# A change to a kernel

A Trainium2 kernel in raw Bass. Each change is traced through the code before it is run; then its result is given, and at the end why.

## The inputs

The reference program's inputs, by name, type and shape:

~~~text
L0_attn_X: float32 [2, 1024, 128]
L0_attn_Wq: float32 [16, 128, 128]
L0_attn_bq: float32 [16, 128]
L0_attn_Wk: float32 [16, 128, 128]
L0_attn_bk: float32 [16, 128]
L0_attn_Wv: float32 [16, 128, 64]
L0_attn_bv: float32 [16, 64]
L0_attn_Wo: float32 [1024, 128]
L0_attn_bo: float32 [128]
L0_attn_gamma: float32 [128]
L0_attn_beta: float32 [128]
L0_attn_lam: float32 []
L0_ffn_index_b: int32 [256]
L0_ffn_index_t: int32 [256]
L0_ffn_sw1: float32 [64, 128]
L0_ffn_sb1: float32 [64]
L0_ffn_sw2: float32 [64, 128]
L0_ffn_sb2: float32 [64]
L0_ffn_sw3: float32 [128, 64]
L0_ffn_sb3: float32 [128]
L0_ffn_s_ln_g: float32 [64]
L0_ffn_s_ln_b: float32 [64]
L0_ffn_sg_w: float32 [1, 128]
L0_ffn_sg_b: float32 [1]
L0_ffn_eg_w: float32 [8, 128]
L0_ffn_eg_b: float32 [8]
L0_ffn_exp_bias: float32 [8]
L0_ffn_ew1: float32 [8, 64, 128]
L0_ffn_eb1: float32 [8, 64]
L0_ffn_ew2: float32 [8, 64, 128]
L0_ffn_eb2: float32 [8, 64]
L0_ffn_ew3: float32 [8, 128, 64]
L0_ffn_eb3: float32 [8, 128]
L0_ffn_sel_ln_g: float32 [64]
L0_ffn_sel_ln_b: float32 [64]
L1_attn_wq_w: float32 [128, 128]
L1_attn_wq_b: float32 [128]
L1_attn_wk_w: float32 [128, 128]
L1_attn_wk_b: float32 [128]
L1_attn_wv_w: float32 [128, 128]
L1_attn_wv_b: float32 [128]
L1_attn_wo_w: float32 [128, 128]
L1_attn_wo_b: float32 [128]
L1_ffn_W_r: float32 [128, 128]
L1_ffn_W_k: float32 [128, 128]
L1_ffn_W_v: float32 [128, 128]
L1_ffn_mu_r: float32 [128]
L1_ffn_mu_k: float32 [128]
~~~

## The kernel

This version passes the check below. Parts that the changes do not touch are left out, as marked.

~~~python
import concourse.bass as bass
from concourse import mybir
from contextlib import ExitStack
F32 = mybir.dt.float32
F16 = mybir.dt.float16
I32 = mybir.dt.int32
ALU = mybir.AluOpType
ACT = mybir.ActivationFunctionType
AX = mybir.AxisListType
B, T, E = 2, 1024, 128
NT = T // 128
TT = B * NT
N = B * T
HF = 512
H0, D0 = 16, 64
H1, D1 = 16, 8
G1 = 4
NX, HE = 8, 64
M = 256
# ... lines 20 to 23 left out
MASKED = -60000.0
def two_layers(nc, a, out):
    ctx = ExitStack()
    with ctx:
        def sb(name, shape, dt=F32):
            return ctx.enter_context(nc.sbuf_tensor(name, shape, dt))
        def sem(name):
            return ctx.enter_context(nc.semaphore(name))
        PS = ctx.enter_context(nc.psum_tensor("PS", [128, 8, 512], F32))
        OT, MISC = PS[:, 6, :], PS[:, 7, :]
        TRB = PS[:, 6, :]
        x = sb("x", [128, TT, E])
        xT = sb("xT", [128, N])
        t1 = sb("t1", [128, TT, E])
        t2 = sb("t2", [128, TT, E])
        t3 = sb("t3", [128, TT, E])
        yT = sb("yT", [128, N])
        ering = sb("ering", [128, 8, 2, HF])
        eflat = ering[:, :, :, :].rearrange("p a b c -> p (a b c)")
        acc = sb("acc", [128, 2, 2, HF])
        region = sb("region", [128, 24576], F16)
# ... lines 45 to 53 left out
        ident = sb("ident", [128, 128])
        ident16 = sb("ident16", [128, 128], F16)
        ones = sb("ones", [128, 64])
        sel = sb("sel", [128, 5, 9])
        wt = sb("wt", [128, 8, 128])
        SW12T, WQT, WKT, WVT, WOT, WRT, WCT, WVV = range(8)
# ... lines 60 to 74 left out
        wvb_b = sb("wvb_b", [128, E])
        eb9 = sb("eb9", [NX + 1, E])
        cols = sb("cols", [128, 16])
        BO, WOB, MUR, MUK, SLG, SLB, LAM, ZERO, PIDX, OMR, OMK, SEG, SEB = range(13)
        ib_b = sb("ib_b", [128, 2, M], I32)
        icol = sb("icol", [128, 2, 2], I32)
# ... lines 81 to 85 left out
        cts = sb("cts", [8, HF], F16)
        st6 = sb("st6", [128, TT + 2, 6])
        mv = sb("mv", [128, TT + 2, 2])
# ... lines 89 to 92 left out
        rstd = sb("rstd", [128, TT + 2])
        nb = sb("nb", [128, TT])
# ... lines 95 to 104 stand in the diff
        mrow = sb("mrow", [1, N], F16)
        kmask = sb("kmask", [128, TT])
        va = sb("va", [128, TT, E])
        gt = sb("gt", [128, 2, 48])
        def flat(t):
            return t[:, :, :].rearrange("p a b -> p (a b)")
        def r16(lo, n):
            return region[:, lo:lo + n]
# ... lines 113 to 123 left out
        rawf = r16(16384, 8192).bitcast(F32)
        G2 = eflat[:, 4096:8192].rearrange("p (k n) -> p k n", n=N)
        yn = acc[:, :, :, :].rearrange("p b s (k c) -> p (b s k) c", c=E)
        lower, upper = r16(0, 8192).bitcast(F32), r16(8192, 8192).bitcast(F32)
# ... lines 128 to 130 left out
        zsT = upper[:, 0:1024].rearrange("p (i m) -> p i m", m=M)
        zmT = upper[0:HE, 1024:1280]
        SH, SHh = [upper[:, 1280 + 1024 * i:2304 + 1024 * i].rearrange("p (i h) -> p i h", h=HE) for i in range(2)]
        SE = flat(t3)[:, 0:1024].rearrange("p (i h) -> p i h", h=HE)
        xm = yc[:, 0:M]
        ohT = on[0:NX + 1, 0:M]
        F = osb[:, 0:M].rearrange("p (k c) -> p k c", k=2)
# ... lines 138 to 148 stand in the diff
        s_ld_b = sem("s_ld_b")
        s_ld_l0 = sem("s_ld_l0")
# ... lines 151 to 192 left out
        s_yt_mm = sem("s_yt_mm")
# ... lines 194 to 203 left out
        s_iota_ok = sem("s_iota_ok")
# ... lines 205 to 207 left out
        s_wm_ok = sem("s_wm_ok")
# ... lines 209 to 211 left out
        s_x3_act = sem("s_x3_act")
        s_gm_ok = sem("s_gm_ok")
        s_g2_ok = sem("s_g2_ok")
        s_one_ok = sem("s_one_ok")
# ... lines 216 to 230 left out
        s_x3_ok = sem("s_x3_ok")
        s_x3t_mm = sem("s_x3t_mm")
        s_x3t_ev = sem("s_x3t_ev")
        s_b1_ok = sem("s_b1_ok")
# ... lines 235 to 251 stand in the diff
        s_max1 = sem("s_max1")
        s_maxed1 = sem("s_maxed1")
# ... lines 254 to 258 left out
        s_c_dma1 = [sem(f"s_c_dma1{i}") for i in range(2)]
# ... lines 260 to 292 left out
            def link(ins):
                count[0] += 1
                ins.then_inc(done, 1)
                eng.wait_ge(done, count[0])
# ... lines 297 to 319 left out
        def _(sp):
# ... lines 321 to 383 left out
            def spread_r(n, half):
# ... lines 385 to 391 left out
                sp.dma_start(RB[n % 2][64 * half:64 * half + 64, :],
                             scr[half:half + 1, :].to_broadcast([64, HF])).then_inc(s_rb_dma[n % 2][half], 16)
# ... lines 394 to 398 left out
            for n in range(-1, last0 + 1):
# ... lines 400 to 421 left out
                if n == -1:
                    sp.dma_start(bv_b[:, :], a["L0_attn_bv"].rearrange("h (o d) -> o (h d)", o=1).to_broadcast([128, H0 * D0])).then_inc(s_ld_l0, 16)
                    load_rest()
# ... lines 425 to 450 stand in the diff
                    sp.dma_start(rc[32 * j:32 * j + 32, 0, :],
                                 osb[32 * j + 8:32 * j + 9, :].rearrange("o (p c) -> o p c", c=16)).then_inc(s_sum_dma1, 16)
            def sums_back1(hf):
# ... lines 454 to 458 left out
                for j in range(4):
                    sp.dma_start(rcp[32 * j:32 * j + 32, :], scr1[j * HF:j * HF + HF].rearrange(
                        "(o q) -> o q", o=1).to_broadcast([32, HF])).then_inc(s_rcp_dma1, 16)
            for n in range(-1, last1 + 1):
# ... lines 463 to 469 left out
                    sums_out1(2 * n)
                if n + 1 < last1:
# ... lines 472 to 477 stand in the diff
                    sp.wait_ge(s_o_ok, i + 1)
                else:
                    sp.wait_ge(s_o3_ok, 1)
                sp.dma_start(ov[:, 4 * i:4 * i + 4, :], t3[:, 4 * i:4 * i + 4, :]).then_inc(s_out_dma, 16)
            sp.wait_ge(s_out_dma, 64)
        @block.gpsimd
        def _(pool):
            P = nc.gpsimd
# ... lines 486 to 490 left out
            P.memset(ones[:, :], 1.0).then_inc(s_ones_ok, 1)
            def scale_q(h):
# ... lines 493 to 495 left out
                P.tensor_scalar(wq_s[:, :], wq_raw[:, :], SCALE0, 1.0, ALU.mult, ALU.mult).then_inc(s_wqs_ok, 1)
            def subtract(n, s):
                q = 8 * n + s
                e1, e2 = E1[s % 4], E2[s % 4]
                pool.wait_ge(s_rho_ok, q + 1)
# ... lines 501 to 515 stand in the diff
                if (n, s) == (1, 2):
                    link(P.tensor_scalar(fcol[:, :], fc[:, 0, :], float(T), 1.0, ALU.mult, ALU.mult))
                    P.tensor_tensor(fcol[:, :], fcol[:, :], fc[:, 1, :], ALU.add).then_inc(s_idx_ok, 1)
                    pool.wait_ge(s_idx_ok, 1)
                if (n, s) == (1, 3):
                    P.memset(cols[:, ZERO:ZERO + 1], 0.0)
                    link(P.iota(cols[:, PIDX:PIDX + 1], [[0, 1]], base=0, channel_multiplier=1,
                                allow_small_or_imprecise_dtypes=True))
                    pool.wait_ge(s_xt_mm, 4)
# ... lines 525 to 545 stand in the diff
                    link(P.memset(sel[:, :, :], 0.0))
                    for e in range(2):
                        r = slice(HE * e, HE * e + HE)
# ... lines 549 to 565 stand in the diff
                if n == 3 and 1 <= s < 5:
                    pool.wait_ge(s_xn_ok, TT)
                    at = slice(4 * s - 4, 4 * s)
                    P.tensor_tensor(x[:, at, :], x[:, at, :], bet_b[:, :].unsqueeze(1).to_broadcast([128, 4, E]),
                                    ALU.add).then_inc(s_xb_ok, 1)
            scale_q(0)
            for n in range(last0):
                h, b = divmod(n, 2)
                for s in range(8):
                    subtract(n, s)
# ... lines 576 to 581 stand in the diff
                    pool.wait_ge(s_pv1, 30 * (n - 1))
                pool.wait_ge(s_v1_ev, 1)
                P.tensor_copy(vst[:, b, :, :, 0:8], va[:, b * NT:b * NT + NT, 32 * g:32 * g + 32].rearrange(
                    "p k (j d) -> p k j d", j=4)).then_inc(s_stv_ok, 1)
            def weigh1(hf):
# ... lines 587 to 589 left out
                P.tensor_tensor(on[:, :], osb[:, :], rcp[:, :], ALU.mult).then_inc(s_on1_ok, 1)
            def parts1(hf):
# ... lines 592 to 596 left out
                P.tensor_copy(c4[:, :, 0, :], cmv).then_inc(s_chi1, 1)
                pool.wait_ge(s_chi1, hf + 1)
                P.tensor_tensor(c4[:, :, 1, :], cmv, c4[:, :, 0, :], ALU.subtract).then_inc(s_c_ok1, 1)
            def add_out1(hf):
                n, qh = divmod(hf, 2)
# ... lines 602 to 605 left out
                P.tensor_tensor(yT[:, at], yT[:, at], yc[:, :], ALU.add).then_inc(s_y1_ok, 1)
# ... lines 607 to 626 left out
        def _(act):
            A = nc.scalar
# ... lines 629 to 653 left out
            def exponent(n, s, p):
# ... lines 655 to 659 left out
                A.activation((E1, E2)[p][s % 4], PS[:, bank:bank + 2, :].rearrange("p a b -> p (a b)"), ACT.Exp,
                             bias=nmx[:, 2 * s + p:2 * s + p + 1], scale=1.0,
# ... lines 662 to 670 left out
            def high_k(m, part):
# ... lines 672 to 674 left out
                A.activation(KT[m % 2][:, part, 0, :], PS[:, 2, :] if (m, part) == (0, 1) else MISC, ACT.Identity,
                             bias=bqk[:, m // 2, 1 + part:2 + part]).then_inc(s_khi_ok, 1)
# ... lines 677 to 713 left out
            CT16 = MISC.bitcast(F16)[:, 0:HF]
            def shifted(dst, src, lo, done):
# ... lines 716 to 724 stand in the diff
            def keep_z(i):
                act.wait_ge(s_zt_mm, i + 1)
                A.activation(yT[0:64, 512 * i:512 * i + 512], PS[0:64, 2 + i % 2, :], ACT.Identity,
                             scale=cols[0:64, SLG:SLG + 1], bias=cols[0:64, SLB:SLB + 1]).then_inc(s_zt_ev, 1)
            def gate(k):
                act.wait_ge(s_act_a, k)
            for b in range(2):
                lo = NT * b
                root(lo, lo + NT)
# ... lines 734 to 753 stand in the diff
            keep_x2(3)
            act.wait_ge(s_gate_a, 1)
            A.activation(gt[:, :, 0:9], gt[:, :, 0:9], ACT.Sigmoid).then_inc(s_gate_b, 1)
            act.wait_ge(s_gate_a, 2)
            A.activation(gt[:, :, 36:37], gt[:, :, 35:36], ACT.Sigmoid).then_inc(s_gate_b, 1)
            act.wait_ge(s_act_a, 2)
            A.activation(ME[:, :, :, :].rearrange("p k e h -> p (k e h)"), MH[:, :, :, :].rearrange(
                "p k e h -> p (k e h)"), ACT.Sigmoid).then_inc(s_act_b, 1)
            act.wait_ge(s_act_a, 3)
            A.activation(SE[:, NT:TT, :], SH[:, NT:TT, :], ACT.Sigmoid).then_inc(s_act_b, 1)
# ... lines 764 to 771 stand in the diff
                act.wait_ge(s_zst_mm, i + 1)
                A.activation(zsT[:, 2 * i:2 * i + 2, :].rearrange("p i m -> p (i m)"), PS[:, 4 + i, :], ACT.Identity,
                             scale=cols[:, SEG:SEG + 1], bias=0.0).then_inc(s_zst_ev, 1)
            act.wait_ge(s_zst_mm, 3)
            A.activation(zmT, PS[0:HE, 2, 0:M], ACT.Identity, scale=cols[0:HE, SLG:SLG + 1],
                         bias=0.0).then_inc(s_zst_ev, 1)
            act.wait_ge(s_eo_mm, 1)
# ... lines 779 to 800 stand in the diff
                    act.wait_ge(s_on1_ok, hf)
                A.activation(osb[:, :], OT, ACT.Copy).then_inc(s_os1_ok, 1)
# ... lines 803 to 809 stand in the diff
                if hf < 4:
                    A.activation(yT[:, hf * HF:hf * HF + HF], MISC, ACT.Identity,
                                 bias=cols[:, WOB:WOB + 1]).then_inc(s_yc1_ok, 1)
# ... lines 813 to 815 left out
                A.activation(yc[:, :], MISC, ACT.Copy).then_inc(s_yc1_ok, 1)
# ... lines 817 to 820 left out
            for n in range(-1, last1 + 1):
                for t in range(32):
# ... lines 823 to 826 left out
                    if 0 <= n < last1:
# ... lines 828 to 832 left out
                        A.activation(ering[:, c % 8, :, :], PS[:, at:at + 2, :], ACT.Exp,
                                     scale=SCALE1).then_inc(s_exps1, 1)
# ... lines 835 to 848 left out
        def _(dve):
            V = nc.vector
            link = chained(dve, s_dve_chain)
            A3 = lambda ap, n: ap.unsqueeze(1).to_broadcast([128, n, ap.shape[1]])
            B3 = lambda ap, w: ap.unsqueeze(2).to_broadcast([128, ap.shape[1], w])
            def stats(tile, lo=0, hi=TT):
                for i in range(lo, hi):
                    ins = V.bn_stats(st6[:, i, :], tile(i))
                link(ins)
                for i in range(lo, hi):
                    ins = V.bn_aggr(mv[:, i, :], st6[:, i, :])
# ... lines 860 to 882 left out
            def last_tiles(dst, src, lo):
                for i in range(lo + NT // 2, lo + NT):
                    ins = V.tensor_scalar(dst[:, i, :], src(i), mv[:, i, 0:1], rstd[:, i:i + 1], ALU.subtract, ALU.mult)
                return ins
            def weights_of_rows():
                dve.wait_ge(s_idx_ok, 1)
                for k in range(2):
                    ins = V.tensor_scalar(yc[:, k * M:k * M + M], fb[:, :], fcol[:, k:k + 1], None, ALU.is_equal)
                link(ins)
                link(V.reduce_sum(wm[:, :], yc[:, :].rearrange("p (k m) -> p k m", k=2), AX.X))
                V.reciprocal(wm[:, :], wm[:, :]).then_inc(s_wm_ok, 1)
            def constants():
# ... lines 895 to 905 stand in the diff
            def maximum(n, s, p):
                u = 16 * n + 2 * s + p
                bank = ring(2 * s + p)
                dve.wait_ge(s_fill, u + 1)
                V.tensor_reduce(nmx[:, 2 * s + p:2 * s + p + 1], PS[:, bank:bank + 2, :].rearrange("p a b -> p (a b)"),
                                AX.X, ALU.max, negate=True).then_inc(s_max, 1)
# ... lines 912 to 918 left out
            def low_k(m, part):
                dve.wait_ge(s_khi_ok, 2 * m + part + 1)
                V.scalar_tensor_tensor(out=KT[m % 2][:, part, 1, :],
                                       in0=PS[:, 2, :] if (m, part) == (0, 1) else MISC, scalar=bqk[:, m // 2, 1 + part:2 + part],
                                       in1=KT[m % 2][:, part, 0, :], op0=ALU.add, op1=ALU.subtract).then_inc(s_klo_ok, 1)
            def low_q(m):
                dve.wait_ge(s_qhi_ok, m + 1)
                V.scalar_tensor_tensor(out=QT[m % 2][:, 1, :], in0=PS[:, Q_PAIR:Q_PAIR + 2, :].rearrange("p a b -> p (a b)"),
                                       scalar=bqk[:, m // 2, 0:1], in1=QT[m % 2][:, 0, :], op0=ALU.add,
                                       op1=ALU.subtract).then_inc(s_qlo_ok, 1)
# ... lines 929 to 1088 left out
            V.tensor_tensor(MHh[:, :, NX, :], sm[:, :, 64:128], A3(sb12_b[:, 64:128], 2), ALU.add).then_inc(s_m_ev, 1)
# ... lines 1090 to 1104 left out
            V.tensor_tensor(me, me, B3(rstd[:, :], HE), ALU.mult).then_inc(s_zs_ok, 1)
# ... lines 1106 to 1113 left out
            for b in range(2):
                dve.wait_ge(s_sc_mm, b + 1)
                link(add_sum(b, 1))
                moments(lambda i: x[:, i, :], NT * b, NT * b + NT)
                shift(NT * b, NT * b + NT)
# ... lines 1119 to 1143 stand in the diff
                    dve.wait_ge(s_c_ok1, hf)
                V.reduce_max(cm[:, :], mxp[:, hf % 2, :].rearrange("p (a h) -> p a h", h=2),
                             AX.X).then_inc(s_cmax1, 1)
# ... lines 1147 to 1151 left out
            def norm4(j):
# ... lines 1153 to 1157 left out
                for i in range(4 * j, 4 * j + 4):
                    ins = V.tensor_scalar(t1[:, i, :], x[:, i, :], mv[:, i, 0:1], rstd[:, i:i + 1], ALU.subtract,
                                          ALU.mult)
                ins.then_inc(s_x4_ok, 1)
            def mix(j):
# ... lines 1163 to 1168 left out
                for mu, om, dst, done in ((MUK, OMK, flat(t3), s_xk_ok), (MUR, OMR, flat(va), s_xr_ok)):
                    link(V.tensor_scalar(dst[:, lo:hi], xT[:, lo:hi], cols[:, mu:mu + 1], None, ALU.mult))
                    V.scalar_tensor_tensor(out=dst[:, first:hi], in0=xT[:, first - 1:hi - 1], scalar=cols[:, om:om + 1],
                                           in1=dst[:, first:hi], op0=ALU.mult, op1=ALU.add).then_inc(done, 1)
            def square(j):
# ... lines 1174 to 1176 left out
                V.tensor_tensor(yT[:, at], yT[:, at], yT[:, at], ALU.mult).then_inc(s_k2_ok, 1)
            def open_o(j):
# ... lines 1179 to 1181 left out
                ins = V.tensor_tensor(t3[:, at, :], t1[:, at, :], PS[:, BO4[j], :].rearrange("p (i c) -> p i c", c=128),
                                      ALU.mult)
                if j < 3:
                    ins.then_inc(s_om_ok, 1)
                    return
                link(ins)
                V.tensor_tensor(t3[:, at, :], t3[:, at, :], x[:, at, :], ALU.add).then_inc(s_o3_ok, 1)
            for n in range(-1, last1 + 1):
                for t in range(32):
                    qh, v = divmod(t, 16)
                    qt, kh, hp = v // 4, (v // 2) % 2, v % 2
                    if n + 1 < last1:
                        c = 32 * (n + 1) + t
# ... lines 1195 to 1201 stand in the diff
                    if t == 16 and n + 1 < last1:
                        row_max1(2 * (n + 1))
# ... lines 1204 to 1226 left out
        def _(pe):
            MM = nc.tensor.matmul
# ... lines 1229 to 1233 left out
            TR(PS[:, 4, 320:336], rawf[0:16, 3156:3284], ident[0:16, 0:16]).then_inc(s_bias_mm, 1)
# ... lines 1235 to 1360 left out
            def tok(v, i):
                return v[:, i * 128:i * 128 + 128]
            PIECES = {3: (0, 1), 4: (2, 3), 5: (4, 5), 6: (6, 7)}
            for n in range(-1, last0 + 1):
                prv, own, nxt = n >= 1, 0 <= n < last0, n + 1 < last0
                for s in range(8):
# ... lines 1367 to 1410 left out
                    if s == 6 and n == 0:
                        project_v(1)
# ... lines 1413 to 1419 stand in the diff
                        for i in range(4):
                            MM(MISC[0:NX + 1, 128:256], sel[:, i, :], ew3P[:, i, :], start=(i == 0), stop=False)
                        MM(MISC[0:NX + 1, 128:256], sel[0:HE, 4, :], sw3T, start=False, stop=True).then_inc(s_sel_mm, 1)
# ... lines 1423 to 1499 left out
            for k in range(2):
                dst = PS[:, 6, k * 128:k * 128 + 128]
# ... lines 1502 to 1510 left out
            for i in range(NT):
                for k in range(2):
                    mm = MM(tile_of(0)(i), tok(G2[:, k, :], i), F[:, k, :], start=(k == 0), stop=(k == 1))
# ... lines 1514 to 1516 left out
            for i in range(NT, TT):
                MM(tile_of(2)(i), yT[0:HE + 1, i * 128:i * 128 + 128], sw3B, start=True, stop=False)
# ... lines 1519 to 1558 stand in the diff
                    if n == last1 - 1:
# ... lines 1560 to 1563 left out
                q0 = b * T + qh * HF
                for i in range(2):
                    r = slice(64 * i, 64 * i + 64)
                    mm = MM(PS[:, at + i, :], KN[r, g, b * T + k * 128:b * T + k * 128 + 128],
                            QZ[hp][g // 2][r, g % 2, q0:q0 + HF], start=True, stop=True)
                mm.then_inc(s_scores1, 1)
            def maxima1(m, t):
# ... lines 1571 to 1576 stand in the diff
                    pe.wait_ge(s_maxed1, c - 2)
                at = turns1(2 * c)
                k0 = b * T + kh * HF
                for i in range(2):
                    r = slice(64 * i, 64 * i + 64)
                    mm = MM(PS[:, at + i, :], QZ[hp][g // 2][r, g % 2, b * T + qt * 128:b * T + qt * 128 + 128],
                            KN[r, g, k0:k0 + HF], start=True, stop=True)
                mm.then_inc(s_max1, 1)
            def values1(n, qh, k, half):
                if k == 0:
                    if qh == 0:
                        pe.wait_ge(s_stv_ok, n + 1)
                    if 2 * n + qh > 0:
                        pe.wait_ge(s_os1_ok, 2 * n + qh)
                pe.wait_ge(s_exps1, 32 * n + 16 * qh + 2 * k + 2)
# ... lines 1592 to 1608 left out
            def four(bank, done, op):
                for i in range(4):
                    mm = op(PS[:, bank, 128 * i:128 * i + 128], i)
                mm.then_inc(done, 1)
            def turn_z1(j):
                pe.wait_ge(s_y1_ok, 4 * G1 - 7 + j)
# ... lines 1615 to 1618 left out
                else:
                    pe.wait_ge(s_os1_ok, 4 * G1)
# ... lines 1621 to 1633 left out
            def mul_o(j):
# ... lines 1635 to 1637 left out
                four(BO4[j], s_o_mm, lambda to, i: MM(to, tok(yT, 4 * j + i), wt[:, WVV, :], start=True, stop=True))
            for n in range(-1, last1 + 1):
                own, nxt = 0 <= n < last1, n + 1 < last1
# ... lines 1641 to 1646 stand in the diff
                        values1(n, t // 16, 0, 0)
                    if (5 <= t < 19 or t > 20) and own:
# ... lines 1649 to 1656 left out
                        to_out1(2 * n - 1, t - 14)
# ... lines 1658 to 1663 stand in the diff
                            turn_z1(0)
# ... lines 1665 to 1691 left out
            mul_k(3)
# ... lines 1693 to 1698 stand in the diff
    import numpy as _np
# ... lines 1700 to 1712 left out
~~~

## The check

Each version is built for the chip and then run in the instruction-level simulator with its race detector on. The run must end, and the outputs must be finite and agree with the reference within bounds. A version can fail by a data race, a semaphore race, a deadlock, NaN or inf, wrong values, a read of memory that it has not written, or a refusal by the build. The simulator fills memory that was never written with NaN and refuses most reads of bytes that still belong to an earlier tile. The race detector takes semaphore waits and drains, with what follows from them, as order. Queue order serves between TensorE's matmuls and transposes, except in the row-tile case below; on another engine it does not order a compute instruction's write after an earlier compute instruction's read, whatever the distance. It also counts as data races, when nothing orders them, two engines on one PSUM bank and 32-partition quadrant, reads included; two matmuls from different row tiles of one tiling mode into one bank and quadrant; and two Pool instructions in which different Q7 cores both read or both write the same 16 partitions, the cores being counted from each operand's start partition. A wait on an engine's compute instruction covers its earlier compute instructions. Most reads of SBUF or PSUM bytes last written under another tensor's name are refused, padding included.

## Change 1, to the kernel above

~~~diff
--- before.py
+++ after.py
@@ -95,10 +95,14 @@
         wm = sb("wm", [128, 2])
         kw = sb("kw", [128, NX])
         var = sb("var", [128, 2, TT + 2])
-        row = sb("row", [1, 10, 128])
-        pcol = sb("pcol", [128, 18])
+        row = sb("row", [1, 2, 128])
+        pcol = sb("pcol", [128, 2])
+        pat = sb("pat", [128, 2])
         bias1 = sb("bias1", [1, 2, 128])
-        wqa = sb("wqa", [128, 2, G1, 128])
+        wqp = sb("wqp", [128, 2, 128])
+        nid16 = sb("nid16", [128, 128], F16)
+        fi = sb("fi", [128, 2, M])
+        fc = sb("fc", [128, 2, 2])
         wo1 = sb("wo1", [128, G1, E])
         rc = sb("rc", [128, 2, 16])
         yc = sb("yc", [128, HF])
@@ -138,11 +142,10 @@
         RB = (osb, rcp)
         scr = nc.dram_tensor("scr", [2, HF], F32, kind="Internal").ap()
         scr1 = nc.dram_tensor("scr1", [4 * HF], F32, kind="Internal").ap()
-        QN = r16(0, 8192).rearrange("p (g t) -> p g t", g=G1)
-        KN = r16(8192, 8192).rearrange("p (g t) -> p g t", g=G1)
+        KN = r16(0, 8192).rearrange("p (g t) -> p g t", g=G1)
+        HI, LO = [[r16(8192 + 4096 * part + 2048 * qk, 2048) for qk in range(2)] for part in range(2)]
         QZ = [[t[:, :].bitcast(F16).rearrange("p (g t) -> p g t", g=2) for t in (flat(t1), flat(t2))],
               [r16(16384 + i * 4096, 4096).rearrange("p (g t) -> p g t", g=2) for i in range(2)]]
-        hs1 = eflat[:, 2 * HF:3 * HF].bitcast(F16).rearrange("p (i c) -> p i c", i=2)
         vst = acc[:, :, :, :].rearrange("p b s t -> p b (s t)").rearrange(
             "p b (k j c) -> p b k j c", k=NT, j=G1)
         s_ld_x = [sem(f"s_ld_x{i}") for i in range(2)]
@@ -235,17 +238,18 @@
         s_b1_mm = sem("s_b1_mm")
         s_b1_ev = sem("s_b1_ev")
         s_pcol_ok = sem("s_pcol_ok")
-        s_wqa_ok = sem("s_wqa_ok")
+        s_wqp_ok = sem("s_wqp_ok")
+        s_wo1_ok = sem("s_wo1_ok")
         s_v1_mm = sem("s_v1_mm")
+        s_v1_raw = sem("s_v1_raw")
         s_v1_ev = sem("s_v1_ev")
         s_p1_mm = sem("s_p1_mm")
-        s_p1_x = sem("s_p1_x")
-        s_p1_ok = sem("s_p1_ok")
+        s_hi1_ok = sem("s_hi1_ok")
+        s_sub1_mm = sem("s_sub1_mm")
+        s_lo1_ok = [sem(f"s_lo1_ok{i}") for i in range(2)]
         s_zero_ok = sem("s_zero_ok")
-        s_qz_dma = sem("s_qz_dma")
         s_mr_ok = sem("s_mr_ok")
-        s_mr_dma = sem("s_mr_dma")
-        s_msk_ok = sem("s_msk_ok")
+        s_qk_dma = [sem(f"s_qk_dma{i}") for i in range(5)]
         s_scores1 = sem("s_scores1")
         s_exps1 = sem("s_exps1")
         s_pv1 = sem("s_pv1")
@@ -425,26 +429,49 @@
                 if own:
                     spread_r(n, 0)
             sp.wait_ge(s_wprep_ev, 3)
-            sp.wait_ge(s_wqa_ok, 1)
+            sp.wait_ge(s_wo1_ok, 1)
             for g in range(G1):
                 for j in range(4):
                     sp.dma_start(wo1[32 * j:32 * j + 8, g, :], wt[32 * g + 8 * j:32 * g + 8 * j + 8, WOT, :]).then_inc(s_wo1_dma, 16)
             sp.wait_ge(s_wo1_dma, 16 * 16)
-            sp.wait_ge(s_mr_ok, 1)
+            def mask_rows(b):
+                at = slice(b * T, b * T + T)
+                sp.wait_ge(s_mr_ok, b + 1)
+                for i in range(2):
+                    sp.dma_start(KN[64 * i + 3:64 * i + 4, :, at], mrow[0:1, at].unsqueeze(1).to_broadcast(
+                        [1, G1, T])).then_inc(s_qk_dma[b], 16)
+            def q_rows(part, r, g, at, done):
+                for jj in range(2):
+                    sp.dma_start(QZ[jj][g // 2][4 * jj + r:128:8, g % 2, at],
+                                 part[32 * g + jj:32 * g + 32:2, at]).then_inc(done, 16)
+            def k_rows(part, r, g, at, done):
+                sp.dma_start(KN[r:128:4, g, at], part[32 * g:32 * g + 32, at]).then_inc(done, 16)
+            def group(g, b=None):
+                at = slice(0, N) if b is None else slice(b * T, b * T + T)
+                done = s_qk_dma[b if g == 0 else g + 1]
+                c = 2 if b == 0 else 4
+                if g == 0:
+                    mask_rows(b)
+                if c == 2:
+                    sp.wait_ge(s_hi1_ok, 2)
+                q_rows(HI[0], 0, g, at, done)
+                q_rows(HI[0], 1, g, at, done)
+                sp.wait_ge(s_hi1_ok, 4 * (c // 2))
+                for r in (0, 2):
+                    k_rows(HI[1], r, g, at, done)
+                sp.wait_ge(s_lo1_ok[c // 2 - 1], 2)
+                q_rows(LO[0], 2, g, at, done)
+                sp.wait_ge(s_lo1_ok[c // 2 - 1], 4)
+                k_rows(LO[1], 1, g, at, done)
             sp.wait_ge(s_zero_ok, 1)
-            for g in range(G1):
-                sp.wait_ge(s_p1_ok, 8 * g + 4)
-                for j in range(4):
-                    sp.dma_start(QZ[j % 2][g // 2][32 * j:32 * j + 27, g % 2, :], QN[32 * j:32 * j + 27, g, :]).then_inc(s_qz_dma, 16)
-                sp.wait_ge(s_p1_ok, 8 * (g + 1))
-                for j in range(4):
-                    sp.dma_start(KN[32 * j + 24:32 * j + 25, g, :], mrow[0:1, :]).then_inc(s_mr_dma, 16)
+            group(0, 0)
+            group(0, 1)
             def c_rows1(n, qh):
                 g, b = divmod(n, 2)
                 sp.wait_ge(s_ct_ev1, 2 * n + qh + 1)
                 at = slice(b * T + qh * HF, b * T + qh * HF + HF)
-                for j in range(4):
-                    sp.dma_start(QZ[j % 2][g // 2][32 * j + 25:32 * j + 27, g % 2, at], cts[2 * j:2 * j + 2, :]).then_inc(s_c_dma1[qh], 16)
+                for jj in range(2):
+                    sp.dma_start(QZ[jj][g // 2][7:128:32, g % 2, at], cts[4 * jj:4 * jj + 4, :]).then_inc(s_c_dma1[qh], 16)
             def sums_out1(hf):
                 sp.wait_ge(s_os1_ok, hf + 1)
                 for j in range(4):
@@ -472,6 +499,8 @@
                     c_rows1(n + 1, 0)
                 if 0 <= n < last1:
                     sums_back1(2 * n)
+                if -1 <= n < G1 - 2:
+                    group(n + 2)
             ov = out.rearrange("b (k p) e -> p (b k) e", p=128)
             for i in range(4):
                 if i < 3:
@@ -501,15 +530,15 @@
                 P.tensor_scalar(e2, e2, rho[:, s:s + 1], 1.0, ALU.mult, ALU.mult).then_inc(s_scl_ok, 1)
                 pool.wait_ge(s_scl_ok, q + 1)
                 P.tensor_tensor(e1, e1, e2, ALU.subtract).then_inc(s_sub_ok, 1)
-            fi = wqa[:, 0, :, :].rearrange("p a c -> p (a c)").rearrange("p (k m) -> p k m", k=2)
-            fc = wqa[:, 1, 0, 0:4].rearrange("p (k m) -> p k m", k=2)
-            def r4(i):
-                return row[0:1, i:i + 4, :].rearrange("o g (j c) -> o g j c", j=4)
+            def by_rows(v):
+                return v.rearrange("p (i d j) -> p i j d", j=2, d=8)
+            def by_heads(v):
+                return v.rearrange("p (i j d) -> p i j d", j=2, d=8)
             def prepare(n, s):
                 if (n, s) == (1, 0):
                     pool.wait_ge(s_ld_c, 16 * N_CONST)
-                    link(P.tensor_copy(fi, ib_b[:, :, :]))
-                    link(P.tensor_copy(fc, icol[:, :, :]))
+                    link(P.tensor_copy(fi[:, :, :], ib_b[:, :, :]))
+                    link(P.tensor_copy(fc[:, :, :], icol[:, :, :]))
                 if (n, s) == (1, 1):
                     link(P.tensor_scalar(fb[:, :], fi[:, 0, :], float(T), 1.0, ALU.mult, ALU.mult))
                     link(P.tensor_tensor(fb[:, :], fb[:, :], fi[:, 1, :], ALU.add))
@@ -525,21 +554,9 @@
                     P.iota(t1[:, :, :].rearrange("p a b -> p (a b)"), [[1, N]], base=0, channel_multiplier=0,
                            allow_small_or_imprecise_dtypes=True).then_inc(s_iota_ok, 1)
                 if (n, s) == (1, 5):
-                    link(P.memset(row[0:1, :, :], 0.0))
                     for qk in range(2):
-                        link(P.tensor_copy(r4(4 * qk)[:, :, :, 0:8],
-                                           bias1[0:1, qk, :].rearrange("o (g j d) -> o g j d", g=4, j=4)))
-                if (n, s) in ((1, 6), (1, 7)):
-                    for qk in range(2):
-                        r = s - 5
-                        link(P.tensor_copy(r4(4 * qk)[:, :, :, 8 * r:8 * r + 8],
-                                           bias1[0:1, qk, :].rearrange("o (g j d) -> o g j d", g=4, j=4)))
-                if (n, s) == (2, 0):
-                    link(P.memset(r4(0)[:, :, :, 24:25], 1.0))
-                    link(P.memset(r4(4)[:, :, :, 25:27], -1.0))
-                    signs = row[0:1, 8:10, :].rearrange("o g (j c) -> o g j c", j=4)
-                    link(P.memset(signs[:, 0, :, 16:24], -1.0))
-                    P.memset(signs[:, 1, :, 8:16], -1.0).then_inc(s_b1_ok, 1)
+                        ins = P.tensor_copy(by_rows(row[0:1, qk, :]), by_heads(bias1[0:1, qk, :]))
+                    ins.then_inc(s_b1_ok, 1)
                 if (n, s) == (2, 1):
                     for e in range(NX):
                         P.memset(kw[:, e:e + 1], float(NX - e))
@@ -549,17 +566,14 @@
                         for i in range(4):
                             link(P.tensor_copy(sel[r, i, 2 * i + e:2 * i + e + 1], cols[r, SEB:SEB + 1]))
                     P.tensor_copy(sel[0:HE, 4, 8:9], cols[0:HE, SLB:SLB + 1]).then_inc(s_sel_ok, 1)
-                if (n, s) == (2, 3):
-                    pool.wait_ge(s_wm_ok, 1)
-                    link(P.memset(wqa[:, :, :, :], 0.0))
-                if (n, s) in ((2, 4), (2, 5), (2, 6)):
+                if (n, s) == (2, 4):
                     for qk in range(2):
-                        r = s - 4
-                        link(P.tensor_copy(
-                            wqa[:, qk, :, :].rearrange("p g (j c) -> p (g j) c", j=4)[:, :, 8 * r:8 * r + 8],
-                            wt[:, WQT + qk, :].rearrange("p (h d) -> p h d", d=8)))
+                        ins = P.tensor_copy(by_rows(wqp[:, qk, :]), by_heads(wt[:, WQT + qk, :]))
+                    ins.then_inc(s_wqp_ok, 1)
+                if (n, s) == (2, 5):
+                    link(P.tensor_scalar(nid16[:, :], ident16[:, :], -1.0, 1.0, ALU.mult, ALU.mult))
                 if (n, s) == (2, 7):
-                    P.memset(wo1[:, :, :], 0.0).then_inc(s_wqa_ok, 1)
+                    P.memset(wo1[:, :, :], 0.0).then_inc(s_wo1_ok, 1)
                 if (n, s) == (3, 0):
                     link(P.tensor_scalar(gam_b[:, :], gam_b[:, :], OUT_SCALE, 1.0, ALU.mult, ALU.mult))
                     link(P.tensor_scalar(bet_b[:, :], bet_b[:, :], OUT_SCALE, 1.0, ALU.mult, ALU.mult))
@@ -576,6 +590,21 @@
                     prepare(n, s)
                     if s == 6 and b == 0 and h + 1 < H0:
                         scale_q(h + 1)
+            for b in range(2):
+                at = slice(b * T, b * T + T)
+                pool.wait_ge(s_x3t_ev, 2 * b + 2)
+                P.tensor_scalar(mrow[0:1, at], xT[0:1, at], 0.0, MASKED, ALU.is_equal, ALU.mult).then_inc(s_mr_ok, 1)
+            pool.wait_ge(s_x3_ok, 2)
+            pool.wait_ge(s_x3_act, 2)
+            link(P.tensor_scalar(kmask[:, :], t3[:, :, 0], 0.0, -1.0, ALU.is_equal, ALU.mult))
+            link(P.tensor_scalar(kmask[:, :], kmask[:, :], 1.0, 1.0, ALU.add, ALU.mult))
+            for b in range(2):
+                link(P.tensor_copy(vst[:, b, :, :, 8:32], kmask[:, b * NT:b * NT + NT].unsqueeze(2).unsqueeze(
+                    3).to_broadcast([128, NT, 4, 24])))
+            pool.wait_ge(s_v1_raw, 4)
+            link(P.tensor_tensor(va[:, :, :], va[:, :, :], wvb_b[:, :].unsqueeze(1).to_broadcast([128, TT, E]), ALU.add))
+            P.tensor_tensor(va[:, :, :], va[:, :, :], kmask[:, :].unsqueeze(2).to_broadcast([128, TT, E]),
+                            ALU.mult).then_inc(s_v1_ev, 1)
             def keep_v1(n):
                 g, b = divmod(n, 2)
                 if n >= 2:
@@ -716,9 +745,10 @@
                 for i in range(lo, lo + NT // 2):
                     ins = A.activation(dst[:, i, :], src(i), ACT.Identity, scale=rstd[:, i:i + 1], bias=nb[:, i:i + 1])
                 ins.then_inc(done, 1)
-            def zeros(dst):
-                act.wait_ge(s_iota_ok, 1)
-                return A.activation(dst, cols[:, ZERO:ZERO + 1].to_broadcast([128, 2048]), ACT.Copy)
+            def constant(dst, k):
+                act.wait_ge(s_pcol_ok, 1)
+                return A.activation(dst, cols[:, ZERO:ZERO + 1].to_broadcast([128, 2048]), ACT.Identity,
+                                    bias=pat[:, k:k + 1], scale=1.0)
             def keep_x2(i):
                 act.wait_ge(s_x2t_mm, i + 1)
                 A.activation(xT[:, 512 * i:512 * i + 512], PS[:, i % 2, :], ACT.Copy).then_inc(s_x2t_ev, 1)
@@ -734,20 +764,19 @@
                 act.wait_ge(s_ln_ok, 2 * b + 1)
                 shifted(yn, tile_of(4 * b), lo, s_yn_act)
                 if b == 1:
-                    act.wait_ge(s_yt_mm, 4)
-                    A.activation(yT[HE:HE + 1, :], cols[HE:HE + 1, ZERO:ZERO + 1].to_broadcast([1, N]), ACT.Identity,
-                                 scale=1.0, bias=ones[HE:HE + 1, 0:1]).then_inc(s_one_ok, 1)
                     act.wait_ge(s_pv_mm, last0)
-                    zeros(rawf[:, 0:2048])
+                    constant(rawf[:, 0:2048], 0)
                 root(lo, lo + NT)
                 act.wait_ge(s_ln_ok, 2 * b + 2)
                 shifted(va, lambda i: x[:, i, :], lo, s_x2_act)
                 if b == 0:
                     keep_x2(0)
                     keep_x2(1)
-                    zeros(flat(t2))
+                    constant(flat(t2), 0)
             act.wait_ge(s_act_a, 1)
             A.activation(SE[:, 0:NT, :], SH[:, 0:NT, :], ACT.Sigmoid).then_inc(s_act_b, 1)
+            A.activation(yT[HE:HE + 1, :], cols[HE:HE + 1, ZERO:ZERO + 1].to_broadcast([1, N]), ACT.Identity,
+                         scale=1.0, bias=ones[HE:HE + 1, 0:1]).then_inc(s_one_ok, 1)
             act.wait_ge(s_gat_mm, 1)
             A.activation(xm, PS[:, 6, 0:M], ACT.Copy).then_inc(s_gat_ev, 1)
             keep_x2(2)
@@ -764,8 +793,10 @@
             keep_z(0)
             keep_z(1)
             act.wait_ge(s_g2_ok, 1)
-            zeros(flat(t1))
-            zeros(rawf[:, 2048:4096]).then_inc(s_zero_ok, 1)
+            constant(flat(t1), 0)
+            constant(rawf[:, 2048:4096], 0)
+            constant(lower[:, 0:2048], 1)
+            constant(lower[:, 2048:4096], 1).then_inc(s_zero_ok, 1)
             act.wait_ge(s_oh_mm, 1)
             A.activation(ohT, PS[0:NX + 1, 7, M:2 * M], ACT.Copy)
             for i in range(2):
@@ -779,22 +810,36 @@
             A.activation(F.rearrange("p k c -> p (k c)"), PS[:, 6, 0:M], ACT.Copy).then_inc(s_f_ok, 1)
             keep_z(2)
             keep_z(3)
+            def high1(b, qk, k, bank):
+                act.wait_ge(s_p1_mm, 4 * b + 2 * qk + k + 1)
+                at = slice(b * T + k * HF, b * T + k * HF + HF)
+                A.activation(HI[qk][:, at], PS[:, bank, :], ACT.Identity, bias=pcol[:, qk:qk + 1],
+                             scale=1.0).then_inc(s_hi1_ok, 1)
+            def low1(qk, k, bank):
+                act.wait_ge(s_sub1_mm, 2 * qk + k + 1)
+                at = slice(T + k * HF, T + k * HF + HF)
+                A.activation(LO[qk][:, at], PS[:, bank, :], ACT.Identity, bias=pcol[:, qk:qk + 1],
+                             scale=1.0).then_inc(s_lo1_ok[1], 1)
             for b in range(2):
                 act.wait_ge(s_ln_ok, 5 + b)
                 shifted(t3, lambda i: x[:, i, :], NT * b, s_x3_act)
                 for i in (2 * b, 2 * b + 1):
                     act.wait_ge(s_x3t_mm, i + 1)
                     A.activation(xT[:, 512 * i:512 * i + 512], PS[:, 4 + i, :], ACT.Copy).then_inc(s_x3t_ev, 1)
+                if b == 0:
+                    for qk in range(2):
+                        for k in range(2):
+                            high1(0, qk, k, P1_BANK[qk][k])
             A.activation(gt[:, 0, 0:1], cols[:, ZERO:ZERO + 1], ACT.Exp)
-            for i in range(32):
-                act.wait_ge(s_p1_mm, i + 1)
-                if i >= 2:
-                    act.wait_ge(s_p1_ok, i - 1)
-                g, qk = i // 8, (i // 4) % 2
-                if i == 0:
-                    act.wait_ge(s_pcol_ok, 1)
-                A.activation(hs1[:, i % 2, :], PS[:, 4 + i % 4, :], ACT.Identity, scale=pcol[:, 8 + qk:9 + qk],
-                             bias=pcol[:, 10 + 4 * qk + g:11 + 4 * qk + g]).then_inc(s_p1_x, 1)
+            for qk in range(2):
+                for k in range(2):
+                    high1(1, qk, k, 6 + k)
+                for k in range(2):
+                    low1(qk, k, 6 + k)
+            for i in range(4):
+                act.wait_ge(s_v1_mm, i + 1)
+                A.activation(va[:, 4 * i:4 * i + 4, :].rearrange("p a b -> p (a b)"), PS[:, 6 + i % 2, :],
+                             ACT.Copy).then_inc(s_v1_raw, 1)
             def copy_out1(hf):
                 act.wait_ge(s_pv1, 15 * (hf + 1))
                 if hf > 0:
@@ -803,7 +848,7 @@
             def ct_copy1(i):
                 act.wait_ge(s_ct_mm1, i + 1)
                 if i >= 1:
-                    act.wait_ge(s_c_dma1[(i - 1) % 2], 64 * ((i - 1) // 2 + 1))
+                    act.wait_ge(s_c_dma1[(i - 1) % 2], 32 * ((i - 1) // 2 + 1))
                 A.activation(cts[:, :], CT16[0:8, :], ACT.Copy).then_inc(s_ct_ev1, 1)
             def copy_y1(hf):
                 act.wait_ge(s_y1_mm, hf + 1)
@@ -895,11 +940,12 @@
                 dve.wait_ge(s_b1_mm, 1)
                 dve.wait_ge(s_sel_mm, 1)
                 dve.wait_ge(s_ld_c, 16 * N_CONST)
-                link(V.tensor_copy(pcol[:, 0:10], MISC[:, 0:10]))
+                V.tensor_copy(pcol[:, :], MISC[:, 0:2])
+                V.reduce_sum(pat[:, 0:1], ident[:, 3:128:64], AX.X)
+                link(V.reduce_sum(pat[:, 1:2], ident[:, 7:128:32], AX.X))
                 V.tensor_tensor(eb9[:, :], eb9[:, :], MISC[0:NX + 1, 128:256], ALU.add).then_inc(s_b1_ev, 1)
-                for qk in range(2):
-                    ins = V.tensor_scalar(pcol[:, 10 + 4 * qk:14 + 4 * qk], pcol[:, 4 * qk:4 * qk + 4],
-                                          pcol[:, 8 + qk:9 + qk], None, ALU.mult)
+                for k, pair in enumerate((ONE_PAIR, MINUS_PAIR)):
+                    ins = V.tensor_scalar(pat[:, k:k + 1], pat[:, k:k + 1], pair, None, ALU.mult)
                 ins.then_inc(s_pcol_ok, 1)
                 V.tensor_scalar(cols[:, OMR:OMR + 1], cols[:, MUR:MUR + 1], -1.0, 1.0, ALU.mult, ALU.add)
                 link(V.tensor_scalar(cols[:, OMK:OMK + 1], cols[:, MUK:MUK + 1], -1.0, 1.0, ALU.mult, ALU.add))
@@ -1119,25 +1165,12 @@
                 if b == 0:
                     dve.wait_ge(s_zt_mm, 4)
                 last_tiles(t3, lambda i: x[:, i, :], NT * b).then_inc(s_x3_ok, 1)
-            dve.wait_ge(s_x3_ok, 2)
-            dve.wait_ge(s_x3_act, 2)
-            link(V.tensor_scalar(kmask[:, :], t3[:, :, 0], 0.0, None, ALU.not_equal))
-            dve.wait_ge(s_x3t_ev, 4)
-            V.tensor_scalar(mrow[0:1, :], xT[0:1, :], 0.0, MASKED, ALU.is_equal, ALU.mult).then_inc(s_mr_ok, 1)
-            for b in range(2):
-                V.tensor_copy(vst[:, b, :, :, 8:32],
-                              kmask[:, b * NT:b * NT + NT].unsqueeze(2).unsqueeze(3).to_broadcast([128, NT, 4, 24])
-                              ).then_inc(s_msk_ok, 1)
-            dve.wait_ge(s_v1_mm, 4)
-            link(V.tensor_tensor(va[:, :, :], PS[:, 0:4, :].rearrange("p a (i c) -> p (a i) c", c=128),
-                                 A3(wvb_b[:, :], TT), ALU.add))
-            V.tensor_tensor(va[:, :, :], va[:, :, :], B3(kmask[:, :], E), ALU.mult).then_inc(s_v1_ev, 1)
-            for i in range(32):
-                g, qk, blk = i // 8, (i // 4) % 2, i % 4
-                dve.wait_ge(s_p1_x, i + 1)
-                V.scalar_tensor_tensor(out=(QN, KN)[qk][:, g, blk * HF:blk * HF + HF], in0=PS[:, 4 + i % 4, :],
-                                       scalar=pcol[:, 4 * qk + g:4 * qk + g + 1], in1=hs1[:, i % 2, :], op0=ALU.add,
-                                       op1=ALU.add).then_inc(s_p1_ok, 1)
+            for qk in range(2):
+                for k in range(2):
+                    dve.wait_ge(s_hi1_ok, 2 * qk + k + 1)
+                    at = slice(k * HF, k * HF + HF)
+                    V.scalar_tensor_tensor(out=LO[qk][:, at], in0=PS[:, P1_BANK[qk][k], :], scalar=pcol[:, qk:qk + 1],
+                                           in1=HI[qk][:, at], op0=ALU.add, op1=ALU.subtract).then_inc(s_lo1_ok[0], 1)
             def row_max1(hf):
                 dve.wait_ge(s_maxed1, 16 * (hf + 1))
                 if hf > 0:
@@ -1195,7 +1228,7 @@
                         at = turns1(2 * c)
                         part = mxp[:, qh, :].rearrange("p (s q h) -> p s q h", s=4, h=2)
                         dve.wait_ge(s_max1, c + 1)
-                        V.reduce_max(part[:, hp:hp + 3:2, qt, kh:kh + 1], PS[:, at:at + 2, :],
+                        V.reduce_max(part[:, 2 * hp:2 * hp + 2, qt, kh:kh + 1], PS[:, at:at + 2, :],
                                      AX.X).then_inc(s_maxed1, 1)
                     if t == 0 and 0 <= n < last1:
                         row_max1(2 * n + 1)
@@ -1413,7 +1446,7 @@
                     if (n, s) == (3, 2):
                         pe.wait_ge(s_klo_ok, 2 * (n + 2))
                         pe.wait_ge(s_b1_ok, 1)
-                        for i in range(10):
+                        for i in range(2):
                             mm = MM(MISC[:, i:i + 1], row[0:1, i, :], ones[0:1, 0:1], start=True, stop=True)
                         mm.then_inc(s_b1_mm, 1)
                         pe.wait_ge(s_sel_ok, 1)
@@ -1519,40 +1552,58 @@
                 for k in range(2):
                     mm = MM(tile_of(2)(i), tok(G2[:, k, :], i), F[:, k, :], start=False, stop=(k == 1))
             mm.then_inc(s_sc_mm, 1)
-            for b in range(2):
+            def turn_x3(b):
                 pe.wait_ge(s_x3_ok, b + 1)
                 pe.wait_ge(s_x3_act, b + 1)
                 for i in range(NT * b, NT * b + NT):
                     mm = TR(tile_of(4 + 2 * b)(i), t3[:, i, :], ident[:, :])
                     if i % 4 == 3:
                         mm.then_inc(s_x3t_mm, 1)
-            pe.wait_ge(s_x3t_ev, 4)
-            def spot(i, base=0, rows=128, w=128):
-                return PS[0:rows, base + i // 4, (i % 4) * 128:(i % 4) * 128 + w]
-            def tiles(done, op):
-                for i in range(TT):
-                    mm = op(i)
-                    if i % 4 == 3:
-                        mm.then_inc(done, 1)
-            tiles(s_v1_mm, lambda i: MM(spot(i), tok(xT, i), wt[:, WVT, :], start=True, stop=True))
-            pe.wait_ge(s_wqa_ok, 1)
-            for i in range(32):
-                g, qk, blk = i // 8, (i // 4) % 2, i % 4
-                if i >= 4:
-                    pe.wait_ge(s_p1_ok, i - 3)
-                MM(PS[:, 4 + i % 4, :], wqa[:, qk, g, :], xT[:, blk * HF:blk * HF + HF], start=True,
+            def project1(b, qk, k, bank):
+                MM(PS[:, bank, :], wqp[:, qk, :], xT[:, b * T + k * HF:b * T + k * HF + HF], start=True,
                    stop=True).then_inc(s_p1_mm, 1)
-            pe.wait_ge(s_p1_ok, 32)
-            pe.wait_ge(s_v1_ev, 1)
-            pe.wait_ge(s_mr_dma, 16 * 16)
-            pe.wait_ge(s_qz_dma, 16 * 16)
+            def less_high1(qk, k, bank):
+                pe.wait_ge(s_hi1_ok, 4 + 2 * qk + k + 1)
+                MM(PS[:, bank, :], nid16[:, :], HI[qk][:, T + k * HF:T + k * HF + HF], start=False,
+                   stop=True).then_inc(s_sub1_mm, 1)
+            def four_v1(i):
+                for j in range(4):
+                    mm = MM(PS[:, 6 + i % 2, 128 * j:128 * j + 128], tok(xT, 4 * i + j), wt[:, WVT, :], start=True, stop=True)
+                mm.then_inc(s_v1_mm, 1)
+            def batch_1(t):
+                if t < 8:
+                    qk, v = divmod(t, 4)
+                    k = v % 2
+                    if v < 2:
+                        if qk == 0:
+                            pe.wait_ge(s_x3t_ev, 3 + k)
+                        else:
+                            pe.wait_ge(s_lo1_ok[1], k + 1)
+                        project1(1, qk, k, 6 + k)
+                    else:
+                        less_high1(qk, k, 6 + k)
+                else:
+                    i = t - 8
+                    if i < 2:
+                        pe.wait_ge(s_lo1_ok[1], 3 + i)
+                    else:
+                        pe.wait_ge(s_v1_raw, i - 1)
+                    four_v1(i)
+            turn_x3(0)
+            pe.wait_ge(s_wqp_ok, 1)
+            pe.wait_ge(s_pcol_ok, 1)
+            pe.wait_ge(s_x3t_ev, 2)
+            for qk in range(2):
+                for k in range(2):
+                    project1(0, qk, k, P1_BANK[qk][k])
+            turn_x3(1)
             pe.wait_ge(s_wo1_dma, 16 * 16)
             def scores1(n, t):
                 g, b = divmod(n, 2)
                 qh, v = divmod(t, 16)
                 k, hp = divmod(v, 2)
                 if t % 16 == 0:
-                    pe.wait_ge(s_c_dma1[qh], 64 * (n + 1))
+                    pe.wait_ge(s_c_dma1[qh], 32 * (n + 1))
                 c = 32 * n + t
                 if n + 1 < last1 or t < 1:
                     pe.wait_ge(s_maxed1, 32 * (n + 1) + t)
@@ -1571,6 +1622,10 @@
                 g, b = divmod(m, 2)
                 qt, kh, hp = t // 4, (t // 2) % 2, t % 2
                 c = 32 * m + t
+                if t == 0 and g == 0:
+                    pe.wait_ge(s_qk_dma[b], 16 * 11)
+                elif t == 0 and b == 0:
+                    pe.wait_ge(s_qk_dma[g + 1], 16 * 9)
                 if c >= 34:
                     pe.wait_ge(s_exps1, c - 33)
                 elif c >= 3:
@@ -1641,6 +1696,8 @@
                 for t in range(32):
                     if nxt:
                         maxima1(n + 1, t)
+                    if n == -1 and t < 12:
+                        batch_1(t)
                     if t < 3 and n >= 1:
                         values1(n - 1, 1, (t + 13) // 2, (t + 13) % 2)
                     if t % 16 == 4 and own:
@@ -1658,6 +1715,8 @@
                     if t == 19 and nxt:
                         if n >= 1:
                             pe.wait_ge(s_yc1_ok, 2 * n)
+                        elif n == -1:
+                            pe.wait_ge(s_v1_raw, 4)
                         spread1(2 * (n + 1))
                     if n == last1 - 1:
                         if t == 2:
@@ -1693,6 +1752,9 @@
             mul_r(3)
             mul_o(3)
 N_CONST = 30
+P1_BANK = ((0, 1), (4, 5))
+ONE_PAIR = (1 + 0x003C00 / 2 ** 23) / 128
+MINUS_PAIR = -(1 + 0x00BC00 / 2 ** 23) / 128
 N_W = 15
 OUT_SHAPE = (B, T, E)
 def kernel(**inputs):
~~~

### Trace

**Step 1. Hunks in order.**
- Buffers: `row`, `pcol` shrink. `wqa` (4 KiB per partition) goes. `pat`, `wqp`, `nid16`, `fi`, `fc` arrive.
- Views: `KN` moves to region 0:8192. `HI`, `LO` take 8192:16384. `QN`, `hs1` go.
- Semaphores: `s_wqp_ok`, `s_wo1_ok`, `s_v1_raw`, `s_hi1_ok`, `s_sub1_mm`, `s_lo1_ok[2]`, `s_qk_dma[5]`.
- SP: `mask_rows`, `q_rows`, `k_rows`, `group`, new `c_rows1`, and `group(n + 2)` in the loop.
- Pool: permuted copies, `nid16`, and the mask, `kmask`, `vst`, `va` work taken from Vector.
- ACT: `constant`, moved ones row, `high1`, `low1`, four `va` copies, wait 32 instead of 64.
- DVE: `pat`, four low parts, new `part` slice.
- PE: two bias columns, `turn_x3`, `project1`, `less_high1`, `batch_1`, waits on `s_qk_dma`.
- Module: `P1_BANK`, `ONE_PAIR`, `MINUS_PAIR`.

**Step 2. Space.** `row` drops 4096 bytes, `wqa` drops 4096. Added are `wqp` 1024, `nid16` 256, `fi` 2048, `fc` 16, `pat` 8. The total falls.

**Step 3. Row layout.** `by_rows` of `by_heads` puts head 2i+j, dim d at row 16i+2d+j. `q_rows` takes `part[32 * g + jj:32 * g + 32:2]`, 16 rows, to partitions `4 * jj + r:128:8`, also 16. With i local to the group, that is 64i+8d+4jj+r. `k_rows` takes 32 rows to `r:128:4`, giving 64i+8d+4j+r. They match. Q holds hi, hi, lo in r = 0, 1, 2, and K holds hi, lo, hi. The products are hi·hi, hi·lo, lo·hi. This agrees.

**Step 4. Constant rows.** Does the fill give fp16 ±1? 0x3C003C00 has exponent 120 and fraction 0x003C00, which is `ONE_PAIR`. 0xBC00BC00 has the sign and fraction 0x00BC00, which is `MINUS_PAIR`. `ident[:, 3:128:64]` sums to 1 on partitions 3 and 67, and `ident[:, 7:128:32]` on 7, 39, 71, 103. Q then holds 1 where K gets the mask (64i+3), and K holds -1 where Q gets c. No `q_rows` or `k_rows` target is 3 mod 4. `cts[4 * jj:4 * jj + 4]` covers slots 2jj and 2jj+1, and the maxima go to `2 * hp:2 * hp + 2`. The orders agree.

**Step 5. `constant` reads `cols[:, ZERO]` without `s_iota_ok`.** It waits `s_pcol_ok`. DVE raises that after `s_sel_mm`, PE raised that after `s_sel_ok`, and Pool raised that at (2, 1), after the memset at (1, 3). The order holds. The ones row loses `s_yt_mm`. ACT has by then waited `s_ln_ok` 3 for the b = 1 tiles that those transposes make. The DVE lines behind that are left out, so this rests on the data flow only.

**Step 6. `lower` filled after `s_g2_ok`.** ACT has also waited `s_gat_mm` before. Which names live in `lower` stands in lines 128 to 130, left out, so nothing is claimed.

**Step 7. PSUM in the b = 0 projection.** `project1(0, ...)` writes banks 0, 1, 4, 5. Banks 4, 5 held the x3 transposes, closed by `pe.wait_ge(s_x3t_ev, 2)`. Banks 0, 1 held sums that DVE read before `s_x3_ok` 1, awaited in `turn_x3(0)`. ACT's `high1` precedes DVE's read of each bank through `s_hi1_ok, 2 * qk + k + 1`. No bank conflict appears.

**Step 8. DMA counts.** `group(0, b)`: mask 2, Q high 4, K high 2, Q low 2, K low 1, total 11, equal to `16 * 11`. Later groups: 9, equal to `16 * 9`. Each semaphore is awaited only at its full total, so partial increments (the Trainium skill's DMA page, on the increment by 16) cannot mislead. `c_rows1` makes two DMAs per half, 32, matching both waits.

**Step 9. Do the waits in `group` cover the source rows?** ACT's order on `s_hi1_ok`: values 1, 2 are Q of batch 0; 3, 4 are K of batch 0; 5, 6 are Q of batch 1; 7, 8 are K of batch 1.

`group(0, 0)`: b = 0, c = 2. It waits `s_hi1_ok` 2, issues Q high on columns 0:1024, waits 4, issues K, waits `s_lo1_ok[0]` 2, then 4. All are covered.

`group(0, 1)`: b = 1, c = 4, `done = s_qk_dma[1]`. `mask_rows(1)` waits `s_mr_ok` 2. Then `if c == 2:` is false and the wait is skipped. `q_rows(HI[0], 0, g, at, done)` and `q_rows(HI[0], 1, g, at, done)` are issued with `at` = 1024:2048. The wait `sp.wait_ge(s_hi1_ok, 4 * (c // 2))`, which is 8, comes only after these four DMAs.

Is there another order? The writers are `high1(1, 0, 0, 6)` and `high1(1, 0, 1, 7)`, increments 5 and 6. SP's strongest earlier wait on that semaphore is 4.
- `s_lo1_ok[0]` 4 comes from DVE after `s_hi1_ok` 4.
- `s_mr_ok` 2 comes from Pool after `s_x3t_ev` 4. ACT raises that in the b = 1 loop, before it issues `high1(1, ...)`.
- `s_zero_ok` is earlier still.

So no chain reaches 5 or 6. The DMAs read `HI[0][0:32, 1024:2048]` while ACT may be writing it.

**Step 10. Would timing hide it?** After `s_x3t_ev` 4, ACT first runs the dummy Exp, then waits for `project1(1, 0, 0, 6)`. That PE matmul sits in `batch_1(0)`, issued after `maxima1(0, 0)`. `maxima1(0, 0)` waits `pe.wait_ge(s_qk_dma[b], 16 * 11)`, all of `group(0, 0)` landed. SP need not await its own DMAs before issuing `group(0, 1)`, so these reads are normally issued before the matmul that feeds HI has started. They would pick up old bytes of `region` (`zsT` covered this place). That tensor name is the same and the bytes were written, so no refusal for unwritten memory is expected. The unordered read and write are a data race on every schedule.

**Step 11. Later groups.** `group(1)` has b None, c = 4, and no first wait, but it follows the wait for 8 inside `group(0, 1)`. It is covered. Only `group(0, 1)` is exposed.

**Step 12. Deadlock.** `group(0, 1)` needs `s_hi1_ok` 8 and `s_lo1_ok[1]` 4, produced through `batch_1(0..7)`. Between those, PE runs `maxima1(0, t)`, which needs `s_qk_dma[0]` and DVE's maxima, not batch 1. Pool gets `s_v1_raw` 4 from `batch_1(8..11)`, before PE's wait at t = 19. No cycle appears in the printed lines.

**Step 13. `less_high1`.** It multiplies fp16 `nid16` by fp16 `HI`, `start=False`, onto the bank that `project1` opened. The PSUM page of the Trainium skill says that this adds where the bit is set. It waits for `s_hi1_ok` of the same half, so ACT's read is over. `nid16` is written at (2, 5), before `s_wo1_ok`, which reaches PE through `s_wo1_dma`. It is ordered.

**Step 14. Weighing.** The certain fault is the unguarded read in `group(0, 1)`. Wrong values in batch 1, group 0 would follow from the same read, but the race detector should name the pair first. The unseen users of `lower` remain a lesser doubt. The forecast is a data race between SP's DMA reads of `HI[0]` and ACT's writes.

Verdict before the run: it fails with a data race (chance of passing: 4 in 100).

### Result

The version produced NaN or inf.

~~~text
NonfiniteError: region has 2 nan elements, 0.01220703125%
~~~

## Trying a fix

Step 9 found this fault. Two NaN at 0.01220703125% make 16384 elements, 16 rows by 1024 columns: one batch's `q_rows` source in `region`. Step 10's old fp32 bytes, read as fp16, likely hold the NaN. Batch 1 needs `s_hi1_ok` 6 before its first `q_rows`.

~~~diff
--- before.py
+++ after.py
@@ -453,6 +453,5 @@
                 if g == 0:
                     mask_rows(b)
-                if c == 2:
-                    sp.wait_ge(s_hi1_ok, 2)
+                sp.wait_ge(s_hi1_ok, 2 * c - 2)
                 q_rows(HI[0], 0, g, at, done)
                 q_rows(HI[0], 1, g, at, done)
~~~

The wait is 2 for `group(0, 0)` and 6 for `group(0, 1)`, so both Q halves are written before their DMAs. Later groups have already passed 8. No deadlock is added: the same call waits for 8 a few lines on, and `batch_1` needs only `s_qk_dma[0]` by way of `maxima1`. Space and DMA counts stay. What remains is a second fault behind this one, such as an unseen user of `lower`, which the fill overwrites. Chance of passing: 77 in 100.

The patched version stopped with an error in the simulator.

~~~text
RuntimeError: I-18415: start=False matmul into PS outside an open accumulation group in that PSUM bank (none started, already stopped, or the data belongs to another group): missing start=True?
~~~

### A second try, on top of the first

The NaN is gone, so the first cause holds; the run now meets a fault it hid. The message refuses a `start=False` matmul into `PS` whose group is not open. The only printed pair that fits is in `batch_1`: at t = 0, 1 `project1` writes banks 6 and 7 with `start=True` and `stop=True`, which closes each group; at t = 2, 3 `less_high1` adds `nid16` times `HI` there with `start=False`. The slip repeats for qk = 1. Step 13 weighed only the written bits. As the message puts it, this `start=False` matmul needs an open group. `stop=False` in `project1` would leave it open while `high1` reads the bank. Repeating the projection inside `less_high1`, after its `s_hi1_ok` wait, opens and closes the group with no read inside it.

~~~diff
--- before.py
+++ after.py
@@ -1564,4 +1564,5 @@
             def less_high1(qk, k, bank):
                 pe.wait_ge(s_hi1_ok, 4 + 2 * qk + k + 1)
+                MM(PS[:, bank, :], wqp[:, qk, :], xT[:, T + k * HF:T + k * HF + HF], start=True, stop=False)
                 MM(PS[:, bank, :], nid16[:, :], HI[qk][:, T + k * HF:T + k * HF + HF], start=False,
                    stop=True).then_inc(s_sub1_mm, 1)
~~~

Each pair now starts with `start=True` and ends with `stop=True`, back to back on PE. `wqp` and `xT` are unchanged, so the bank holds the same projection before `HI` is taken off. The wait for `s_hi1_ok` orders ACT's read before the rewrite, and the added matmul raises no semaphore, so the `s_p1_mm` counts stay. Remaining risks are fp32 and fp16 matmuls in one group, and faults in later code that no run has reached. Chance of passing: 77 in 100.

The patched version passed the check.

The pass bears out the `s_hi1_ok` wait; with it the patch cures the fault, though it was not run on a chip. The `less_high1` hunk gives up part of the change's economy: four projections are made twice. `stop=False` in `project1` stays untested. "`batch_1` needs only `s_qk_dma[0]`" is false: it also waits on `s_x3t_ev`, `s_hi1_ok`, `s_lo1_ok[1]` and `s_v1_raw`, and `maxima1` on DVE's maxima.

## Why change 1 failed

Two rules decide the case. The first comes from the code: semaphore waits or drains, with what follows from them, have to order a DMA's read after the producer's write of the columns that it reads. Before the change, SP waited for `s_p1_ok` at `8 * g + 4` ahead of every copy out of `QN`, and that count covered both batches.

The second comes from the simulator's message: in this kernel, a matmul with `start=False` has to fall inside a group that a `start=True` matmul opened and no `stop=True` has closed. Before the change, each layer 1 projection was one matmul that opened and closed its own group, and nothing was added to it later.

The first fault would harm a chip: the DMA page of the Trainium skill leaves ordering to semaphore waits, so stale Q rows could reach the scores. The second would likely not: by the PSUM page, the flag for the last matmul has no observable effect, and the bits stay set until a first matmul clears them. So for this second fault the `less_high1` hunk likely only quiets the check: it forms the same sum again. Neither was run on a chip.

The trace in hindsight. Step 9 found the missing wait, and its conclusion holds. Step 14 went wrong on the report, and step 10 fell short of it. Step 10 stopped at "no refusal for unwritten memory is expected", and step 14 expected the race detector to speak first, with wrong values as the alternative. Neither weighed NaN, which the check lists. The printed views allowed it: `upper` is `r16(8192, 8192).bitcast(F32)`, while `HI` is a plain F16 view of the same bytes, so a float32 low half may decode as NaN.

Step 13 was right about the written bits, but stopped there. It said that `project1` opened the bank's group and did not read on to the `stop=True` in that same call, which closed it. The second run refused exactly this, so the trace named one of two faults.

The counts of 11 and 9 DMAs and the row maps hold on recount. The patched version passed with the fill of `lower` in place, so the doubt in steps 6 and 14 was not borne out.

To carry over. When a wait is made conditional on batch, compute the producer's count for each batch's first read. If the unguarded read hits bytes last written in another dtype, decode the old bytes in the new dtype and weigh NaN against a race report. For every `start=False` matmul, look up both `start` and `stop` of the matmul before it in that bank; set bits alone do not show that the check accepts it.
